# A change to a kernel

A Trainium2 kernel in raw Bass. Each change is traced through the code before it is run; then its result is given, and at the end why.

## The inputs

The reference program's inputs, by name, type and shape:

~~~text
x: float32 [16, 128, 1024]
ctx_4096: float32 [16, 128, 1024]
g_xattn: float32 [1]
g_ffn: float32 [1]
L0_ffn_router_weight: float32 [64, 1024]
L0_ffn_router_bias: float32 [64]
L0_ffn_expert_bias: float32 [64, 1024]
~~~

## The kernel

This version passes the check below. Parts that the changes do not touch are left out, as marked.

~~~python
from contextlib import ExitStack
import concourse.bass as bass
from concourse import mybir
F32 = mybir.dt.float32
ALU = mybir.AluOpType
ACT = mybir.ActivationFunctionType
AX_X = mybir.AxisListType.X
P = 128
HEADS = 8
TOP = 8
EPS = 1e-5
HALF = 512
UNROLL = 4
RING = 4
def flamingo_block(nc, x, ctx_in, g_xattn, g_ffn, router_w, router_b, expert_b, out):
    B, C, N = x.shape
    E = router_w.shape[0]
    DH = C // HEADS
    CH = N // P
    HC = HALF // P
    CT = 32
    TILES = C // CT
    KVN = CT + 1
    AW = C + HEADS
    GROUPS = [(0, 3), (3, 6), (6, 8)]
    ROOT = float(N) ** 0.5
    FIRST, LOOPS = 2, (B - 5) // UNROLL
    LAST = FIRST + LOOPS * UNROLL
    X, Y, Z = B - 3, B - 2, B - 1
    assert C == P and N == 2 * HALF and CH == 8 and B % RING == 0
    with ExitStack() as stack:
        def sb(name, shape):
            return stack.enter_context(nc.sbuf_tensor(name, shape, F32))
        def bank(name):
            return stack.enter_context(nc.psum_tensor(name, [P, HALF], F32))
        def sem(name):
            return stack.enter_context(nc.semaphore(name))
        x_in = sb("x_in", [P, RING, N])
        c_in = sb("c_in", [P, RING, N])
        x1 = sb("x1", [P, RING, N])
        y = sb("y", [P, 2, N])
        pT = sb("pT", [P, 2, CH, C])
        yT = sb("yT", [P, 2, CH, TILES, KVN])
        q = sb("q", [P, 2, N])
        W = sb("W", [P, 2, AW])
        att = sb("att", [P, 2, CH, C])
        x1T = sb("x1T", [P, 2, CH, C])
        wT = sb("wT", [E, 2, C])
        x_copy = sb("x_copy", [P, N])
        x_squares = sb("x_squares", [P, N])
        squares = sb("squares", [P, N])
        xsum = sb("xsum", [P, RING])
        nm1 = sb("nm1", [P, RING])
        var1 = sb("var1", [P, RING])
# ... lines 55 to 70 left out
        tot = sb("tot", [P, RING])
        rtot = sb("rtot", [P, RING])
        score = sb("score", [P, 2, E])
        top8 = sb("top8", [P, 2, TOP])
        rest = sb("rest", [P, 2, E])
        wx = sb("wx", [P, 2, E])
        wsum = sb("wsum", [P, RING])
        gain = sb("gain", [P, RING])
        A = sb("A", [P, RING])
        shift = sb("shift", [P, RING])
        ident = sb("ident", [P, P])
        fold = sb("fold", [2 * E, E])
        mask = sb("mask", [P, HEADS, DH])
# ... lines 84 to 88 left out
        gf = sb("gf", [P, 1])
        rb = sb("rb", [P, E])
        rw = sb("rw", [E, N])
        rwc = sb("rwc", [E, N])
        rwT = sb("rwT", [P, CH, E])
        rw_stats = sb("rw_stats", [E, 2, 6])
        rw_mv = sb("rw_mv", [E, 2])
        eb_raw = sb("eb_raw", [E, N])
        eb = sb("eb", [E, N])
        turn = [bank("turn0"), bank("turn1")]
        attp = [bank("attp0"), bank("attp1")]
        back = [bank("back0"), bank("back1")]
        mixp = [back[0], bank("mix1")]
        small = bank("small")
        kvp = small[:, 0:KVN]
        wT_p = small[0:E, E:E + C]
        parts_p = small[:, E + C:E + 2 * C]
        logit_p = small[:, E + 2 * C:2 * E + 2 * C]
        wT_last = [attp[1][0:E, 0:C], attp[0][0:E, 0:C]]
        mix_last = [turn[0], turn[1]]
        x_loaded = [sem(f"x_loaded{s}") for s in range(RING)]
        c_loaded = [sem(f"c_loaded{s}") for s in range(RING)]
        stored = [sem(f"stored{s}") for s in range(RING)]
        small_loaded = sem("small_loaded")
        w_loaded = sem("w_loaded")
        zeros_set = sem("zeros_set")
        ident_set = sem("ident_set")
        consts_set = sem("consts_set")
        gates_set = sem("gates_set")
        rw_step = sem("rw_step")
        rw_turned = sem("rw_turned")
        tables_set = sem("tables_set")
        maxed = sem("maxed")
        negated = sem("negated")
        gm_set = sem("gm_set")
        y_turned = sem("y_turned")
        y_taken = sem("y_taken")
        kv_done = sem("kv_done")
        rS_set = sem("rS_set")
# ... lines 128 to 139 left out
        added = sem("added")
        nm2_set = sem("nm2_set")
# ... lines 142 to 151 left out
        e_set = sem("e_set")
        rtot_set = sem("rtot_set")
        score_set = sem("score_set")
        top8_set = sem("top8_set")
        rest_set = sem("rest_set")
        kept = sem("kept")
        gain_set = sem("gain_set")
        shift_set = sem("shift_set")
        rescaled = sem("rescaled")
        w_turned = sem("w_turned")
        wT_set = sem("wT_set")
        mixed = sem("mixed")
        finished = sem("finished")
        block = stack.enter_context(nc.Block())
        def steps(eng, start, step, finish):
            start()
            for i in range(1, FIRST):
                step(i, i, i)
            with eng.Fori(0, LOOPS) as j:
                for k in range(FIRST, FIRST + UNROLL):
                    step(j * UNROLL + k, k, None)
            for i in range(LAST, B - 1):
                step(i, i, i)
            finish()
        def alone(eng, semaphore, value):
            count = value if isinstance(value, int) else eng.to_reg(value)
            eng.wait_ge(consts_set, 1)
            eng.wait_ge(semaphore, count)
        def load_count(t, s):
            return (t - s) * (16 // RING) + 16
        def has(known, off):
            return known is None or 0 <= known + off < B
        @block.sync
        def _(sp):
            def load(ring, src, t, s, done):
                sp.dma_start(ring[:, s, :], src[t]).then_inc(done[s], 16)
            load(c_in, ctx_in, 0, 0, c_loaded)
            load(x_in, x, 0, 0, x_loaded)
            sp.dma_start(gx_raw[:, :], g_xattn.rearrange("(a b) -> a b", a=1).broadcast_to([P, 1])).then_inc(small_loaded, 16)
            sp.dma_start(gf_raw[:, :], g_ffn.rearrange("(a b) -> a b", a=1).broadcast_to([P, 1])).then_inc(small_loaded, 16)
            sp.dma_start(rb[:, :], router_b.rearrange("(a b) -> a b", a=1).broadcast_to([P, E])).then_inc(small_loaded, 16)
            load(c_in, ctx_in, 1, 1, c_loaded)
            sp.dma_start(rw[:, :], router_w).then_inc(w_loaded, 16)
            sp.dma_start(eb_raw[:, :], expert_b).then_inc(w_loaded, 16)
            load(x_in, x, 1, 1, x_loaded)
            for t in (2, 3):
                load(c_in, ctx_in, t, t, c_loaded)
                load(x_in, x, t, t, x_loaded)
            for s in range(RING):
                sp.sem_inc(stored[s], 16)
            def load_c(t, s):
                sp.wait_ge(negated, t - RING + 1)
                load(c_in, ctx_in, t, s, c_loaded)
            def load_x(t, s):
                sp.wait_ge(added, 2 * (t - RING) + 2)
                load(x_in, x, t, s, x_loaded)
            def store(t, s):
                sp.wait_ge(finished, 2 * t + 2)
                sp.dma_start(out[t], x1[:, s, :]).then_inc(stored[s], 16)
            SP_LOOPS = (B - 7 - FIRST) // UNROLL
            for i in range(-3, FIRST):
# ... lines 213 to 231 left out
            for s in range(RING):
                sp.wait_ge(stored[s], 16 * (1 + B // RING + (s == Z % RING)))
        @block.gpsimd
        def _(pool):
            nc.gpsimd.memset(ident[:, :], 0.0).then_inc(zeros_set, 1)
            nc.gpsimd.memset(mask[:, :, :], 1.0).then_inc(zeros_set, 1)
            nc.gpsimd.memset(W[:, :, C:AW], 1.0).then_inc(zeros_set, 1)
            nc.gpsimd.memset(half_neg[:, :], -0.5).then_inc(zeros_set, 1)
            nc.gpsimd.memset(yT[:, :, :, :, CT:KVN], 1.0).then_inc(zeros_set, 1)
            nc.gpsimd.memset(fold[:, :], 0.0).then_inc(zeros_set, 1)
            pool.wait_ge(zeros_set, 6)
            nc.gpsimd.affine_select(out=ident[:, :], in_=ident[:, :], compare_op=ALU.not_equal, fill=1.0,
                                    base=0, pattern=[[-1, P]], channel_multiplier=1).then_inc(ident_set, 1)
            nc.gpsimd.affine_select(out=mask[:, :, :], in_=mask[:, :, :], compare_op=ALU.is_ge, fill=0.0,
                                    base=0, pattern=[[-DH, HEADS], [0, DH]], channel_multiplier=1).then_inc(zeros_set, 1)
            nc.gpsimd.affine_select(out=W[:, :, C:AW], in_=W[:, :, C:AW], compare_op=ALU.is_ge, fill=0.0,
                                    base=0, pattern=[[0, 2], [-DH, HEADS]], channel_multiplier=1).then_inc(zeros_set, 1)
            nc.gpsimd.affine_select(out=fold[:, :], in_=fold[:, :], compare_op=ALU.not_equal, fill=1.0,
                                    base=0, pattern=[[-1, E]], channel_multiplier=1).then_inc(zeros_set, 1)
            pool.wait_ge(zeros_set, 9)
            nc.gpsimd.affine_select(out=mask[:, :, :], in_=mask[:, :, :], compare_op=ALU.is_ge, fill=0.0,
                                    base=DH - 1, pattern=[[DH, HEADS], [0, DH]], channel_multiplier=-1).then_inc(zeros_set, 1)
            nc.gpsimd.affine_select(out=W[:, :, C:AW], in_=W[:, :, C:AW], compare_op=ALU.is_ge, fill=0.0,
                                    base=DH - 1, pattern=[[0, 2], [DH, HEADS]], channel_multiplier=-1).then_inc(zeros_set, 1)
            nc.gpsimd.affine_select(out=fold[:, :], in_=fold[:, :], compare_op=ALU.not_equal, fill=1.0,
                                    base=-E, pattern=[[-1, E]], channel_multiplier=1).then_inc(zeros_set, 1)
            pool.wait_ge(zeros_set, 12)
            nc.gpsimd.tensor_copy(mask[0:1, 0:1, 0:1], mask[0:1, 0:1, 0:1]).then_inc(consts_set, 1)
            def negate(t, s):
                alone(pool, maxed, t + 1)
                nc.gpsimd.tensor_scalar(y[:, s % 2, :], c_in[:, s, :], -1.0, m[:, s:s + 1],
                                        ALU.mult, ALU.add).then_inc(negated, 1)
            def gated_max(t, s):
                nc.gpsimd.tensor_scalar(gm[:, s:s + 1], m[:, s:s + 1], gx[:, 0:1], 1.0,
                                        ALU.mult, ALU.mult).then_inc(gm_set, 1)
            def x_mean(t, s):
                alone(pool, x_summed, t + 1)
                nc.gpsimd.tensor_scalar(nm1[:, s:s + 1], xsum[:, s:s + 1], -1.0 / (N * ROOT), 0.0,
                                        ALU.mult, ALU.add).then_inc(nm1_set, 1)
            def x_scale(t, s):
                alone(pool, x_squared, t + 1)
                nc.gpsimd.tensor_scalar(ve1[:, s:s + 1], var1[:, s:s + 1], EPS, 1.0,
                                        ALU.add, ALU.mult).then_inc(ve1_set, 1)
                alone(pool, ve1_set, t + 1)
                nc.gpsimd.tensor_tensor(r1[:, s:s + 1], ve1[:, s:s + 1], half_neg[:, :], ALU.pow).then_inc(r1_set, 1)
                alone(pool, r1_set, t + 1)
                nc.gpsimd.tensor_scalar(nb1[:, s:s + 1], nm1[:, s:s + 1], r1[:, s:s + 1], ROOT,
                                        ALU.mult, ALU.mult).then_inc(nb1_set, 1)
            def x1_mean(t, s):
                alone(pool, added, 2 * t + 2)
                nc.gpsimd.tensor_scalar(nm2[:, s:s + 1], rowsum[:, s, 0:1], rowsum[:, s, 1:2], -1.0 / (N * ROOT),
                                        ALU.add, ALU.mult).then_inc(nm2_set, 1)
            def x1_scale(t, s):
                alone(pool, squared, t + 1)
                nc.gpsimd.tensor_scalar(ve2[:, s:s + 1], var2[:, s:s + 1], EPS, 1.0,
                                        ALU.add, ALU.mult).then_inc(ve2_set, 1)
                alone(pool, ve2_set, t + 1)
                nc.gpsimd.tensor_tensor(r2[:, s:s + 1], ve2[:, s:s + 1], half_neg[:, :], ALU.pow).then_inc(r2_set, 1)
            def gains(t, s):
                alone(pool, kept, t + 1)
                nc.gpsimd.tensor_scalar(gain[:, s:s + 1], wsum[:, s:s + 1], r2[:, s:s + 1], gf[:, 0:1],
                                        ALU.mult, ALU.mult).then_inc(gain_set, 1)
                alone(pool, gain_set, t + 1)
                nc.gpsimd.tensor_scalar(shift[:, s:s + 1], nm2[:, s:s + 1], gain[:, s:s + 1], ROOT,
                                        ALU.mult, ALU.mult).then_inc(shift_set, 1)
                nc.gpsimd.tensor_scalar(A[:, s:s + 1], gain[:, s:s + 1], 1.0, 1.0,
                                        ALU.mult, ALU.add).then_inc(shift_set, 1)
            def rescale(t, s, cols=slice(0, N)):
                alone(pool, shift_set, 2 * t + 2)
                pool.wait_ge(squared, t + 1)
                pool.wait_ge(x1_turned, 2 * t + 2)
                nc.gpsimd.tensor_scalar(x1[:, s, cols], x1[:, s, cols], A[:, s:s + 1], shift[:, s:s + 1],
                                        ALU.mult, ALU.add).then_inc(rescaled, 1)
            def start():
                negate(0, 0)
                x_mean(0, 0)
                x_scale(0, 0)
                pool.wait_ge(gates_set, 2)
                gated_max(0, 0)
                negate(1, 1)
                gated_max(1, 1)
                x_mean(1, 1)
                alone(pool, y_turned, 2)
                negate(2, 2)
                gated_max(2, 2)
                x_scale(1, 1)
                x_mean(2, 2)
                alone(pool, y_turned, 4)
                negate(3, 3)
                gated_max(3, 3)
                x_scale(2, 2)
                x1_mean(0, 0)
                x1_scale(0, 0)
                x_mean(3, 3)
            def step(i, k, known):
                x1_mean(i, k % RING)
                if has(known, 2):
                    x_scale(i + 2, (k + 2) % RING)
                gains(i - 1, (k - 1) % RING)
                if has(known, 3):
                    alone(pool, y_turned, 2 * i + 4)
                    negate(i + 3, (k + 3) % RING)
                    gated_max(i + 3, (k + 3) % RING)
                rescale(i - 1, (k - 1) % RING)
                x1_scale(i, k % RING)
                if has(known, 3):
                    x_mean(i + 3, (k + 3) % RING)
            def finish():
                x1_mean(Z, Z % RING)
                gains(Y, Y % RING)
                x1_scale(Z, Z % RING)
                rescale(Y, Y % RING)
                gains(Z, Z % RING)
                rescale(Z, Z % RING, slice(HALF, N))
            steps(pool, start, step, finish)
        @block.scalar
        def _(act):
            def gates():
                act.wait_ge(small_loaded, 48)
                nc.scalar.activation(gx[:, :], gx_raw[:, :], ACT.Tanh).then_inc(gates_set, 1)
                nc.scalar.activation(gf[:, :], gf_raw[:, :], ACT.Tanh).then_inc(gates_set, 1)
            def query(t, s):
                act.wait_ge(nb1_set, t + 1)
                nc.scalar.activation(q[:, s % 2, :], x_in[:, s, :], ACT.Exp, bias=nb1[:, s:s + 1],
                                     scale=r1[:, s:s + 1]).then_inc(q_set, 1)
            def expert_exp(t, s):
                act.wait_ge(nmax_set, t + 1)
                nc.scalar.activation(e[:, s % 2, :], lg[:, s % 2, :], ACT.Exp, bias=nmax[:, s:s + 1],
                                     accum_out=tot[:, s:s + 1]).then_inc(e_set, 1)
            def take_x1(t, s):
                for h in range(2):
                    act.wait_ge(x1_turned, 2 * t + h + 1)
                    nc.scalar.copy(x1T[:, s % 2, HC * h:HC * h + HC, :],
                                   turn[h][:, :].rearrange("p (c n) -> p c n", c=HC)).then_inc(x1T_set, 1)
            def take_parts(t, s):
                act.wait_ge(parts_done, t + 1)
                nc.scalar.copy(parts[:, :], parts_p).then_inc(parts_set, 1)
            def take_w(t, s, src=wT_p):
                act.wait_ge(w_turned, t + 1)
                nc.scalar.copy(wT[:, s % 2, :], src).then_inc(wT_set, 1)
            def take_y(t, s, h):
                src = turn[h][:, :].rearrange("p (c n) -> p c n", c=HC)
                act.wait_ge(y_turned, 2 * t + h + 1)
                nc.scalar.activation(pT[:, s % 2, HC * h:HC * h + HC, :], src, ACT.Exp, scale=-1.0).then_inc(y_taken, 1)
                nc.scalar.copy(yT[:, s % 2, HC * h:HC * h + HC, :, 0:CT],
                               turn[h][:, :].rearrange("p (c t n) -> p c t n", c=HC, t=TILES)).then_inc(y_taken, 1)
            def x_sum(t, s):
                act.wait_ge(x_loaded[s], load_count(t, s))
                nc.scalar.activation(x_copy[:, :], x_in[:, s, :], ACT.Copy,
                                     accum_out=xsum[:, s:s + 1]).then_inc(x_summed, 1)
            def x_square(t, s):
                act.wait_ge(nm1_set, t + 1)
                nc.scalar.activation(x_squares[:, :], x_in[:, s, :], ACT.Square, bias=nm1[:, s:s + 1], scale=1.0 / ROOT,
                                     accum_out=var1[:, s:s + 1]).then_inc(x_squared, 1)
            def square(t, s):
                act.wait_ge(nm2_set, t + 1)
                nc.scalar.activation(squares[:, :], x1[:, s, :], ACT.Square, bias=nm2[:, s:s + 1], scale=1.0 / ROOT,
                                     accum_out=var2[:, s:s + 1]).then_inc(squared, 1)
            def rescale_half(t, s):
                act.wait_ge(shift_set, 2 * t + 2)
                nc.scalar.activation(x1[:, s, 0:HALF], x1[:, s, 0:HALF], ACT.Identity, bias=shift[:, s:s + 1],
                                     scale=A[:, s:s + 1]).then_inc(rescaled, 1)
            def start():
                x_sum(0, 0)
                gates()
                x_square(0, 0)
                take_y(0, 0, 0)
                take_y(0, 0, 1)
                query(0, 0)
                x_sum(1, 1)
                take_y(1, 1, 0)
                take_y(1, 1, 1)
                x_square(1, 1)
                x_sum(2, 2)
                query(1, 1)
                act.wait_ge(kv_done, 1)
                take_y(2, 2, 0)
                take_y(2, 2, 1)
                x_square(2, 2)
                take_x1(0, 0)
                square(0, 0)
                x_sum(3, 3)
            def step(i, k, known):
                take_parts(i - 1, (k - 1) % RING)
                act.wait_ge(attended, 3 * i)
                query(i + 1, (k + 1) % RING)
                if has(known, 2):
                    act.wait_ge(kv_done, i + 1)
                    take_y(i + 2, (k + 2) % RING, 0)
                expert_exp(i - 1, (k - 1) % RING)
                if has(known, 2):
                    take_y(i + 2, (k + 2) % RING, 1)
                    x_square(i + 2, (k + 2) % RING)
                take_x1(i, k % RING)
                take_w(i - 1, (k - 1) % RING)
                square(i, k % RING)
                if has(known, 3):
                    x_sum(i + 3, (k + 3) % RING)
            def finish():
                take_parts(Y, Y % RING)
                expert_exp(Y, Y % RING)
                take_x1(Z, Z % RING)
                square(Z, Z % RING)
                take_parts(Z, Z % RING)
                take_w(Y, Y % RING, wT_last[0])
                expert_exp(Z, Z % RING)
                take_w(Z, Z % RING, wT_last[1])
                rescale_half(Z, Z % RING)
            steps(act, start, step, finish)
        @block.vector
        def _(dve):
            def gate_mask():
                dve.wait_ge(consts_set, 1)
                dve.wait_ge(gates_set, 2)
                nc.vector.tensor_scalar(maskg[:, :], mask[:, :, :].rearrange("p h d -> p (h d)"), gx[:, 0:1], -1.0,
                                        ALU.mult, ALU.mult).then_inc(tables_set, 1)
            def router_centre():
                dve.wait_ge(w_loaded, 32)
                for h in range(2):
                    nc.vector.bn_stats(rw_stats[:, h, :], rw[:, HALF * h:HALF * h + HALF]).then_inc(rw_step, 1)
                dve.wait_ge(rw_step, 2)
                nc.vector.bn_aggr(rw_mv[:, :], rw_stats[:, :, :]).then_inc(rw_step, 1)
                dve.wait_ge(rw_step, 3)
                nc.vector.tensor_scalar(rwc[:, :], rw[:, :], rw_mv[:, 0:1], None, ALU.subtract).then_inc(rw_step, 1)
                nc.vector.tensor_scalar(eb[:, :], eb_raw[:, :], gf[0:E, 0:1], None, ALU.mult).then_inc(tables_set, 1)
            def router_take():
                dve.wait_ge(rw_turned, 1)
                nc.vector.tensor_copy(rwT[:, :, :], mixp[1][:, 0:CH * E].rearrange("p (c e) -> p c e", c=CH)
                                      ).then_inc(tables_set, 1)
            def sums(g):
                a, b = GROUPS[g]
                return attp[g % 2][:, 0:(b - a) * AW].rearrange("p (c w) -> p c w", c=b - a)
            def invert(t, s, g):
                a, b = GROUPS[g]
                dve.wait_ge(attended, 3 * t + g + 1)
                nc.vector.reciprocal(rG[:, s % 2, a:b, :], sums(g)[:, :, C:AW]).then_inc(rG_set, 1)
            def divide(t, s, g):
                a, b = GROUPS[g]
                dve.wait_ge(rG_set, 3 * t + g + 1)
                nc.vector.tensor_tensor(att[:, s % 2, a:b, :].rearrange("p c (h d) -> p c h d", h=HEADS),
                                        sums(g)[:, :, 0:C].rearrange("p c (h d) -> p c h d", h=HEADS),
                                        rG[:, s % 2, a:b, :].unsqueeze(3).broadcast_to([P, b - a, HEADS, DH]),
                                        ALU.mult).then_inc(divided, 1)
            def add(t, s, h):
                cols = slice(HALF * h, HALF * h + HALF)
                if h == 0:
                    dve.wait_ge(stored[s], load_count(t, s))
                    dve.wait_ge(gm_set, t + 1)
                dve.wait_ge(turned_back, 2 * t + h + 1)
                nc.vector.scalar_tensor_tensor(out=x1[:, s, cols], in0=x_in[:, s, cols], scalar=gm[:, s:s + 1],
                                               in1=back[h][:, :], op0=ALU.add, op1=ALU.add,
                                               accum_out=rowsum[:, s, h:h + 1]).then_inc(added, 1)
            def final(t, s, h, parts=1, mixp=mixp):
                cols = slice(HALF * h, HALF * h + HALF)
                if h == 0:
                    dve.wait_ge(rescaled, t + parts)
                dve.wait_ge(mixed, 2 * t + h + 1)
                nc.vector.tensor_tensor(x1[:, s, cols], mixp[h][:, :], x1[:, s, cols], ALU.add).then_inc(finished, 1)
            def ctx_max(t, s):
                dve.wait_ge(c_loaded[s], load_count(t, s))
                nc.vector.tensor_reduce(m[:, s:s + 1], c_in[:, s, :], AX_X, ALU.max).then_inc(maxed, 1)
            def invert_kv(t, s):
                dve.wait_ge(kv_done, t + 1)
                nc.vector.reciprocal(rS[:, s % 2:s % 2 + 1], kvp[:, CT:KVN]).then_inc(rS_set, 1)
            def weights(t, s):
                dve.wait_ge(rS_set, t + 1)
                nc.vector.scalar_tensor_tensor(out=W[:, s % 2, 0:C].rearrange("p (t n) -> p t n", t=TILES),
                                               in0=kvp[:, 0:CT].unsqueeze(1).broadcast_to([P, TILES, CT]),
                                               scalar=rS[:, s % 2:s % 2 + 1],
                                               in1=maskg[:, :].rearrange("p (t n) -> p t n", t=TILES),
                                               op0=ALU.mult, op1=ALU.mult).then_inc(W_set, 1)
            def logits(t, s):
                dve.wait_ge(logits_done, t + 1)
                dve.wait_ge(r2_set, t + 1)
                nc.vector.scalar_tensor_tensor(out=lg[:, s % 2, :], in0=logit_p, scalar=r2[:, s:s + 1],
                                               in1=rb[:, :], op0=ALU.mult, op1=ALU.add).then_inc(lg_set, 1)
            def logit_max(t, s):
                dve.wait_ge(lg_set, t + 1)
                nc.vector.tensor_reduce(nmax[:, s:s + 1], lg[:, s % 2, :], AX_X, ALU.max,
                                        negate=True).then_inc(nmax_set, 1)
            def invert_total(t, s):
                dve.wait_ge(e_set, t + 1)
                nc.vector.reciprocal(rtot[:, s:s + 1], tot[:, s:s + 1]).then_inc(rtot_set, 1)
            def scores(t, s):
                dve.wait_ge(rtot_set, t + 1)
                nc.vector.tensor_scalar(score[:, s % 2, :], e[:, s % 2, :], rtot[:, s:s + 1], None,
                                        ALU.mult).then_inc(score_set, 1)
            def find_top(t, s):
                alone(dve, score_set, t + 1)
                nc.vector.max(top8[:, s % 2, :], score[:, s % 2, :]).then_inc(top8_set, 1)
            def drop_top(t, s):
                alone(dve, top8_set, t + 1)
                nc.vector.match_replace(rest[:, s % 2, :], top8[:, s % 2, :], score[:, s % 2, :], 0.0).then_inc(rest_set, 1)
            def keep_top(t, s):
                dve.wait_ge(rest_set, t + 1)
                nc.vector.scalar_tensor_tensor(out=wx[:, s % 2, :], in0=score[:, s % 2, :], scalar=1.0,
                                               in1=rest[:, s % 2, :], op0=ALU.mult, op1=ALU.subtract,
                                               accum_out=wsum[:, s:s + 1]).then_inc(kept, 1)
            def start():
                ctx_max(0, 0)
                gate_mask()
                ctx_max(1, 1)
                router_centre()
                invert_kv(0, 0)
                weights(0, 0)
                ctx_max(2, 2)
                invert(0, 0, 0)
                invert(0, 0, 1)
                divide(0, 0, 0)
                divide(0, 0, 1)
                router_take()
                invert(0, 0, 2)
                invert_kv(1, 1)
                divide(0, 0, 2)
                weights(1, 1)
                ctx_max(3, 3)
                add(0, 0, 0)
                add(0, 0, 1)
            def step(i, k, known):
                b, f, c, n = k % RING, (k - 1) % RING, (k - 2) % RING, (k + 1) % RING
                invert(i, b, 0)
                invert(i, b, 1)
                divide(i, b, 0)
                divide(i, b, 1)
                if has(known, -2):
                    final(i - 2, c, 0)
                invert(i, b, 2)
                divide(i, b, 2)
                logits(i - 1, f)
                logit_max(i - 1, f)
                add(i, b, 0)
                invert_total(i - 1, f)
                add(i, b, 1)
                scores(i - 1, f)
                invert_kv(i + 1, n)
                find_top(i - 1, f)
                weights(i + 1, n)
                drop_top(i - 1, f)
                keep_top(i - 1, f)
                if has(known, 3):
                    ctx_max(i + 3, (k + 3) % RING)
                if has(known, -2):
                    final(i - 2, c, 1)
            def finish():
                x_, y_, z = X % RING, Y % RING, Z % RING
                invert(Z, z, 0)
                invert(Z, z, 1)
                divide(Z, z, 0)
                divide(Z, z, 1)
                final(X, x_, 0)
                invert(Z, z, 2)
                divide(Z, z, 2)
                logits(Y, y_)
                logit_max(Y, y_)
                add(Z, z, 0)
                invert_total(Y, y_)
                add(Z, z, 1)
                scores(Y, y_)
                find_top(Y, y_)
                drop_top(Y, y_)
                keep_top(Y, y_)
                final(X, x_, 1)
                logits(Z, z)
                logit_max(Z, z)
                final(Y, y_, 0)
                invert_total(Z, z)
                scores(Z, z)
                find_top(Z, z)
                drop_top(Z, z)
                keep_top(Z, z)
                final(Y, y_, 1)
                final(Z, z, 0, 2, mix_last)
                final(Z, z, 1, 2, mix_last)
            steps(dve, start, step, finish)
        @block.tensor
        def _(pe):
            pe.wait_ge(ident_set, 1)
            def turn_y(t, s):
                pe.wait_ge(negated, t + 1)
                for h in range(2):
                    for j in range(HC):
                        col = HALF * h + P * j
                        last = nc.tensor.transpose(turn[h][:, P * j:P * j + P], y[:, s % 2, col:col + P], ident[:, :])
                    last.then_inc(y_turned, 1)
            def kvs(t, s):
                for ch in range(CH):
                    if ch % HC == 0:
                        pe.wait_ge(y_taken, 4 * t + 2 * (ch // HC) + 2)
                    for g in range(TILES):
                        rows = slice(CT * g, CT * g + CT)
                        last = nc.tensor.matmul(kvp[rows, :], pT[:, s % 2, ch, rows], yT[:, s % 2, ch, g, :],
                                                start=(ch == 0), stop=(ch == CH - 1))
                last.then_inc(kv_done, 1)
            def attend(t, s, g):
                a, b = GROUPS[g]
                for ch in range(a, b):
                    o = (ch - a) * AW
                    last = nc.tensor.matmul(attp[g % 2][:, o:o + AW], q[:, s % 2, P * ch:P * ch + P],
                                            W[:, s % 2, :], start=True, stop=True)
                last.then_inc(attended, 1)
            def first_attend(t, s):
                pe.wait_ge(q_set, t + 1)
                pe.wait_ge(W_set, t + 1)
                attend(t, s, 0)
            def centred_turn():
                pe.wait_ge(rw_step, 4)
                for ch in range(CH):
                    last = nc.tensor.transpose(mixp[1][:, E * ch:E * ch + E], rwc[:, P * ch:P * ch + P],
                                               ident[0:E, 0:E])
                last.then_inc(rw_turned, 1)
            def turn_back(t, s, h):
                pe.wait_ge(divided, 3 * t + 2 + h)
                for j in range(HC):
                    last = nc.tensor.transpose(back[h][:, P * j:P * j + P], att[:, s % 2, HC * h + j, :], ident[:, :])
                last.then_inc(turned_back, 1)
            def turn_x1(t, s):
                for h in range(2):
                    pe.wait_ge(added, 2 * t + h + 1)
                    for j in range(HC):
                        col = HALF * h + P * j
                        last = nc.tensor.transpose(turn[h][:, P * j:P * j + P], x1[:, s, col:col + P], ident[:, :])
                    last.then_inc(x1_turned, 1)
            def route(t, s):
                for ch in range(CH):
                    if ch % HC == 0:
                        pe.wait_ge(x1T_set, 2 * t + ch // HC + 1)
                    odd = ch % 2
                    last = nc.tensor.matmul(parts_p[E * odd:E * odd + E, :], rwT[:, ch, :], x1T[:, s % 2, ch, :],
                                            start=(ch < 2), stop=(ch >= CH - 2))
                last.then_inc(parts_done, 1)
            def fold_parts(t, s):
                pe.wait_ge(parts_set, t + 1)
                nc.tensor.matmul(logit_p, parts[:, :], fold[:, :], start=True, stop=True).then_inc(logits_done, 1)
            def turn_w(t, s, dst=wT_p):
                alone(pe, kept, t + 1)
                nc.tensor.transpose(dst, wx[:, s % 2, :], ident[:, :]).then_inc(w_turned, 1)
            def mix(t, s, h, mixp=mixp):
                pe.wait_ge(wT_set, t + 1)
                nc.tensor.matmul(mixp[h][:, :], wT[:, s % 2, :], eb[:, HALF * h:HALF * h + HALF],
                                 start=True, stop=True).then_inc(mixed, 1)
            def start():
                turn_y(0, 0)
                kvs(0, 0)
                turn_y(1, 1)
                first_attend(0, 0)
                attend(0, 0, 1)
                centred_turn()
                pe.wait_ge(y_taken, 8)
                turn_y(2, 2)
                pe.wait_ge(divided, 1)
                attend(0, 0, 2)
                kvs(1, 1)
                turn_back(0, 0, 0)
                turn_back(0, 0, 1)
                pe.wait_ge(y_taken, 12)
                turn_x1(0, 0)
                first_attend(1, 1)
                attend(1, 1, 1)
                pe.wait_ge(tables_set, 3)
                route(0, 0)
            def step(i, k, known):
                b, f, c, n = k % RING, (k - 1) % RING, (k - 2) % RING, (k + 1) % RING
                pe.wait_ge(divided, 3 * i + 1)
                attend(i, b, 2)
                fold_parts(i - 1, f)
                if has(known, 2):
                    pe.wait_ge(x1T_set, 2 * i)
                    turn_y(i + 2, (k + 2) % RING)
                if has(known, -2):
                    pe.wait_ge(finished, 2 * i - 3)
                turn_back(i, b, 0)
                pe.wait_ge(added, 2 * i)
                turn_back(i, b, 1)
                pe.wait_ge(lg_set, i)
                kvs(i + 1, n)
                if has(known, -2):
                    if has(known, -3):
                        pe.wait_ge(finished, 2 * i - 4)
                    mix(i - 2, c, 1)
                if has(known, 2):
                    pe.wait_ge(y_taken, 4 * i + 12)
                turn_x1(i, b)
                turn_w(i - 1, f)
                pe.wait_ge(divided, 3 * i + 3)
                first_attend(i + 1, n)
                attend(i + 1, n, 1)
                pe.wait_ge(added, 2 * i + 1)
                mix(i - 1, f, 0)
                pe.wait_ge(wT_set, i)
                route(i, b)
            def finish():
                x_, y_, z = X % RING, Y % RING, Z % RING
                pe.wait_ge(divided, 3 * Z + 1)
                attend(Z, z, 2)
                fold_parts(Y, y_)
                pe.wait_ge(finished, 2 * X + 1)
                turn_back(Z, z, 0)
                turn_back(Z, z, 1)
                pe.wait_ge(finished, 2 * X)
                mix(X, x_, 1)
                pe.wait_ge(x1T_set, 2 * Z)
                turn_x1(Z, z)
                pe.wait_ge(lg_set, Y + 1)
                route(Z, z)
                pe.wait_ge(divided, 3 * Z + 3)
                turn_w(Y, y_, wT_last[0])
                fold_parts(Z, z)
                mix(Y, y_, 0)
                pe.wait_ge(finished, 2 * X + 2)
                mix(Y, y_, 1)
                turn_w(Z, z, wT_last[1])
                pe.wait_ge(x1T_set, 2 * Z + 2)
                mix(Z, z, 0, mix_last)
                mix(Z, z, 1, mix_last)
            steps(pe, start, step, finish)
_INS = ['x', 'ctx_4096', 'g_xattn', 'g_ffn', 'L0_ffn_router_weight', 'L0_ffn_router_bias', 'L0_ffn_expert_bias']
_OUT = ((16, 128, 1024), 'float32')
def kernel(**inputs):
# ... lines 750 to 755 left out
    for name in _INS:
        a = _np.ascontiguousarray(inputs[name])
        arrays[f"in_{name}_dram"] = a
        args.append(nc.dram_tensor(f"in_{name}_dram", a.shape, _mybir.dt.from_np(a.dtype), kind="ExternalInput").ap())
    shape, dtype = _OUT
    args.append(nc.dram_tensor("out_dram", shape, _mybir.dt.from_np(_np.dtype(dtype)), kind="ExternalOutput").ap())
# ... lines 762 to 765 left out
~~~

## The check

Each version is built for the chip and then run in the instruction-level simulator with its race detector on. The run must end, and the outputs must be finite and agree with the reference within bounds. A version can fail by a data race, a semaphore race, a deadlock, NaN or inf, wrong values, a read of memory that it has not written, or a refusal by the build. The simulator fills memory that was never written with NaN and refuses most reads of bytes that still belong to an earlier tile.

## Change 1, to the kernel above

~~~diff
--- before.py
+++ after.py
@@ -2,6 +2,7 @@
 import concourse.bass as bass
 from concourse import mybir
 F32 = mybir.dt.float32
+BF16 = mybir.dt.bfloat16
 ALU = mybir.AluOpType
 ACT = mybir.ActivationFunctionType
 AX_X = mybir.AxisListType.X
@@ -27,10 +28,10 @@
     FIRST, LOOPS = 2, (B - 5) // UNROLL
     LAST = FIRST + LOOPS * UNROLL
     X, Y, Z = B - 3, B - 2, B - 1
-    assert C == P and N == 2 * HALF and CH == 8 and B % RING == 0
+    assert C == P and 2 * E == P and N == 2 * HALF and CH == 8 and B % RING == 0
     with ExitStack() as stack:
-        def sb(name, shape):
-            return stack.enter_context(nc.sbuf_tensor(name, shape, F32))
+        def sb(name, shape, dtype=F32):
+            return stack.enter_context(nc.sbuf_tensor(name, shape, dtype))
         def bank(name):
             return stack.enter_context(nc.psum_tensor(name, [P, HALF], F32))
         def sem(name):
@@ -45,7 +46,8 @@
         W = sb("W", [P, 2, AW])
         att = sb("att", [P, 2, CH, C])
         x1T = sb("x1T", [P, 2, CH, C])
-        wT = sb("wT", [E, 2, C])
+        wx_parts = sb("wx_parts", [P, 2, 4, E], BF16)
+        wT = sb("wT", [2 * E, 2, 2, C], BF16)
         x_copy = sb("x_copy", [P, N])
         x_squares = sb("x_squares", [P, N])
         squares = sb("squares", [P, N])
@@ -74,6 +76,7 @@
         top8 = sb("top8", [P, 2, TOP])
         rest = sb("rest", [P, 2, E])
         wx = sb("wx", [P, 2, E])
+        wx_rest = sb("wx_rest", [P, E])
         wsum = sb("wsum", [P, RING])
         gain = sb("gain", [P, RING])
         A = sb("A", [P, RING])
@@ -93,18 +96,23 @@
         rwT = sb("rwT", [P, CH, E])
         rw_stats = sb("rw_stats", [E, 2, 6])
         rw_mv = sb("rw_mv", [E, 2])
-        eb_raw = sb("eb_raw", [E, N])
-        eb = sb("eb", [E, N])
+        eb_raw = sb("eb_raw", [2 * E, N])
+        eb = sb("eb", [2 * E, N])
+        eb_rest = sb("eb_rest", [2 * E, N])
+        eb_high = sb("eb_high", [2 * E, N], BF16)
+        eb_mid = sb("eb_mid", [2 * E, N], BF16)
+        eb_high_low = sb("eb_high_low", [2 * E, N], BF16)
+        ident16 = sb("ident16", [P, P], BF16)
         turn = [bank("turn0"), bank("turn1")]
         attp = [bank("attp0"), bank("attp1")]
         back = [bank("back0"), bank("back1")]
         mixp = [back[0], bank("mix1")]
         small = bank("small")
         kvp = small[:, 0:KVN]
-        wT_p = small[0:E, E:E + C]
-        parts_p = small[:, E + C:E + 2 * C]
-        logit_p = small[:, E + 2 * C:2 * E + 2 * C]
-        wT_last = [attp[1][0:E, 0:C], attp[0][0:E, 0:C]]
+        parts_p = small[:, E:E + C]
+        logit_p = small[:, E + C:2 * E + C]
+        wT_p = mixp[1][:, 0:2 * C]
+        wT_last = [attp[1][:, 0:2 * C], attp[0][:, 0:2 * C]]
         mix_last = [turn[0], turn[1]]
         x_loaded = [sem(f"x_loaded{s}") for s in range(RING)]
         c_loaded = [sem(f"c_loaded{s}") for s in range(RING)]
@@ -118,6 +126,7 @@
         rw_step = sem("rw_step")
         rw_turned = sem("rw_turned")
         tables_set = sem("tables_set")
+        eb_step = sem("eb_step")
         maxed = sem("maxed")
         negated = sem("negated")
         gm_set = sem("gm_set")
@@ -155,6 +164,7 @@
         top8_set = sem("top8_set")
         rest_set = sem("rest_set")
         kept = sem("kept")
+        wx_split = sem("wx_split")
         gain_set = sem("gain_set")
         shift_set = sem("shift_set")
         rescaled = sem("rescaled")
@@ -192,7 +202,8 @@
             sp.dma_start(rb[:, :], router_b.rearrange("(a b) -> a b", a=1).broadcast_to([P, E])).then_inc(small_loaded, 16)
             load(c_in, ctx_in, 1, 1, c_loaded)
             sp.dma_start(rw[:, :], router_w).then_inc(w_loaded, 16)
-            sp.dma_start(eb_raw[:, :], expert_b).then_inc(w_loaded, 16)
+            for k in range(2):
+                sp.dma_start(eb_raw[E * k:E * k + E, :], expert_b).then_inc(w_loaded, 16)
             load(x_in, x, 1, 1, x_loaded)
             for t in (2, 3):
                 load(c_in, ctx_in, t, t, c_loaded)
@@ -255,7 +266,9 @@
                                     base=DH - 1, pattern=[[0, 2], [DH, HEADS]], channel_multiplier=-1).then_inc(zeros_set, 1)
             nc.gpsimd.affine_select(out=fold[:, :], in_=fold[:, :], compare_op=ALU.not_equal, fill=1.0,
                                     base=-E, pattern=[[-1, E]], channel_multiplier=1).then_inc(zeros_set, 1)
-            pool.wait_ge(zeros_set, 12)
+            pool.wait_ge(ident_set, 1)
+            nc.gpsimd.tensor_copy(ident16[:, :], ident[:, :]).then_inc(zeros_set, 1)
+            pool.wait_ge(zeros_set, 13)
             nc.gpsimd.tensor_copy(mask[0:1, 0:1, 0:1], mask[0:1, 0:1, 0:1]).then_inc(consts_set, 1)
             def negate(t, s):
                 alone(pool, maxed, t + 1)
@@ -302,6 +315,21 @@
                 pool.wait_ge(x1_turned, 2 * t + 2)
                 nc.gpsimd.tensor_scalar(x1[:, s, cols], x1[:, s, cols], A[:, s:s + 1], shift[:, s:s + 1],
                                         ALU.mult, ALU.add).then_inc(rescaled, 1)
+            def split_high():
+                pool.wait_ge(eb_step, 1)
+                nc.gpsimd.tensor_copy(eb_high[:, :], eb[:, :]).then_inc(eb_step, 1)
+            def split_rest():
+                pool.wait_ge(eb_step, 2)
+                nc.gpsimd.tensor_tensor(eb_rest[:, :], eb[:, :], eb_high[:, :], ALU.subtract).then_inc(eb_step, 1)
+            def split_mid():
+                pool.wait_ge(eb_step, 3)
+                nc.gpsimd.tensor_copy(eb_mid[:, :], eb_rest[:, :]).then_inc(eb_step, 1)
+            def split_low():
+                pool.wait_ge(eb_step, 4)
+                nc.gpsimd.tensor_tensor(eb_high_low[:, :], eb_rest[:, :], eb_mid[:, :], ALU.subtract).then_inc(eb_step, 1)
+                pool.wait_ge(eb_step, 5)
+                nc.gpsimd.tensor_copy(eb_high_low[0:E, :], eb_high[0:E, :]).then_inc(eb_step, 1)
+                pool.wait_ge(eb_step, 6)
             def start():
                 negate(0, 0)
                 x_mean(0, 0)
@@ -316,6 +344,8 @@
                 gated_max(2, 2)
                 x_scale(1, 1)
                 x_mean(2, 2)
+                split_high()
+                split_rest()
                 alone(pool, y_turned, 4)
                 negate(3, 3)
                 gated_max(3, 3)
@@ -323,6 +353,8 @@
                 x1_mean(0, 0)
                 x1_scale(0, 0)
                 x_mean(3, 3)
+                split_mid()
+                split_low()
             def step(i, k, known):
                 x1_mean(i, k % RING)
                 if has(known, 2):
@@ -368,7 +400,7 @@
                 nc.scalar.copy(parts[:, :], parts_p).then_inc(parts_set, 1)
             def take_w(t, s, src=wT_p):
                 act.wait_ge(w_turned, t + 1)
-                nc.scalar.copy(wT[:, s % 2, :], src).then_inc(wT_set, 1)
+                nc.scalar.copy(wT[:, s % 2, :, :], src.rearrange("p (k c) -> p k c", k=2)).then_inc(wT_set, 1)
             def take_y(t, s, h):
                 src = turn[h][:, :].rearrange("p (c n) -> p c n", c=HC)
                 act.wait_ge(y_turned, 2 * t + h + 1)
@@ -423,10 +455,10 @@
                     take_y(i + 2, (k + 2) % RING, 1)
                     x_square(i + 2, (k + 2) % RING)
                 take_x1(i, k % RING)
-                take_w(i - 1, (k - 1) % RING)
                 square(i, k % RING)
                 if has(known, 3):
                     x_sum(i + 3, (k + 3) % RING)
+                take_w(i - 1, (k - 1) % RING)
             def finish():
                 take_parts(Y, Y % RING)
                 expert_exp(Y, Y % RING)
@@ -446,14 +478,14 @@
                 nc.vector.tensor_scalar(maskg[:, :], mask[:, :, :].rearrange("p h d -> p (h d)"), gx[:, 0:1], -1.0,
                                         ALU.mult, ALU.mult).then_inc(tables_set, 1)
             def router_centre():
-                dve.wait_ge(w_loaded, 32)
+                dve.wait_ge(w_loaded, 48)
                 for h in range(2):
                     nc.vector.bn_stats(rw_stats[:, h, :], rw[:, HALF * h:HALF * h + HALF]).then_inc(rw_step, 1)
                 dve.wait_ge(rw_step, 2)
                 nc.vector.bn_aggr(rw_mv[:, :], rw_stats[:, :, :]).then_inc(rw_step, 1)
                 dve.wait_ge(rw_step, 3)
                 nc.vector.tensor_scalar(rwc[:, :], rw[:, :], rw_mv[:, 0:1], None, ALU.subtract).then_inc(rw_step, 1)
-                nc.vector.tensor_scalar(eb[:, :], eb_raw[:, :], gf[0:E, 0:1], None, ALU.mult).then_inc(tables_set, 1)
+                nc.vector.tensor_scalar(eb[:, :], eb_raw[:, :], gf[:, 0:1], None, ALU.mult).then_inc(eb_step, 1)
             def router_take():
                 dve.wait_ge(rw_turned, 1)
                 nc.vector.tensor_copy(rwT[:, :, :], mixp[1][:, 0:CH * E].rearrange("p (c e) -> p c e", c=CH)
@@ -527,6 +559,21 @@
                 nc.vector.scalar_tensor_tensor(out=wx[:, s % 2, :], in0=score[:, s % 2, :], scalar=1.0,
                                                in1=rest[:, s % 2, :], op0=ALU.mult, op1=ALU.subtract,
                                                accum_out=wsum[:, s:s + 1]).then_inc(kept, 1)
+            def split_high(t, s):
+                dve.wait_ge(kept, t + 1)
+                nc.vector.tensor_copy(wx_parts[:, s % 2, 0:4:3, :],
+                                      wx[:, s % 2, :].unsqueeze(1).broadcast_to([P, 2, E])).then_inc(wx_split, 1)
+            def split_rest(t, s):
+                dve.wait_ge(wx_split, 4 * t + 1)
+                nc.vector.tensor_tensor(wx_rest[:, :], wx[:, s % 2, :], wx_parts[:, s % 2, 0, :],
+                                        ALU.subtract).then_inc(wx_split, 1)
+            def split_mid(t, s):
+                dve.wait_ge(wx_split, 4 * t + 2)
+                nc.vector.tensor_copy(wx_parts[:, s % 2, 1, :], wx_rest[:, :]).then_inc(wx_split, 1)
+            def split_low(t, s):
+                dve.wait_ge(wx_split, 4 * t + 3)
+                nc.vector.tensor_tensor(wx_parts[:, s % 2, 2, :], wx_rest[:, :], wx_parts[:, s % 2, 1, :],
+                                        ALU.subtract).then_inc(wx_split, 1)
             def start():
                 ctx_max(0, 0)
                 gate_mask()
@@ -553,9 +600,9 @@
                 invert(i, b, 1)
                 divide(i, b, 0)
                 divide(i, b, 1)
+                invert(i, b, 2)
                 if has(known, -2):
                     final(i - 2, c, 0)
-                invert(i, b, 2)
                 divide(i, b, 2)
                 logits(i - 1, f)
                 logit_max(i - 1, f)
@@ -568,10 +615,14 @@
                 weights(i + 1, n)
                 drop_top(i - 1, f)
                 keep_top(i - 1, f)
+                split_high(i - 1, f)
+                split_rest(i - 1, f)
+                if has(known, -2):
+                    final(i - 2, c, 1)
+                split_mid(i - 1, f)
                 if has(known, 3):
                     ctx_max(i + 3, (k + 3) % RING)
-                if has(known, -2):
-                    final(i - 2, c, 1)
+                split_low(i - 1, f)
             def finish():
                 x_, y_, z = X % RING, Y % RING, Z % RING
                 invert(Z, z, 0)
@@ -590,6 +641,10 @@
                 find_top(Y, y_)
                 drop_top(Y, y_)
                 keep_top(Y, y_)
+                split_high(Y, y_)
+                split_rest(Y, y_)
+                split_mid(Y, y_)
+                split_low(Y, y_)
                 final(X, x_, 1)
                 logits(Z, z)
                 logit_max(Z, z)
@@ -599,6 +654,10 @@
                 find_top(Z, z)
                 drop_top(Z, z)
                 keep_top(Z, z)
+                split_high(Z, z)
+                split_rest(Z, z)
+                split_mid(Z, z)
+                split_low(Z, z)
                 final(Y, y_, 1)
                 final(Z, z, 0, 2, mix_last)
                 final(Z, z, 1, 2, mix_last)
@@ -663,12 +722,20 @@
                 pe.wait_ge(parts_set, t + 1)
                 nc.tensor.matmul(logit_p, parts[:, :], fold[:, :], start=True, stop=True).then_inc(logits_done, 1)
             def turn_w(t, s, dst=wT_p):
-                alone(pe, kept, t + 1)
-                nc.tensor.transpose(dst, wx[:, s % 2, :], ident[:, :]).then_inc(w_turned, 1)
+                pe.wait_ge(wx_split, 4 * t + 4)
+                for k in range(2):
+                    last = nc.tensor.matmul(dst[:, C * k:C * k + C],
+                                            wx_parts[:, s % 2, 2 * k:2 * k + 2, :].rearrange("p k e -> p (k e)"),
+                                            ident16[:, :], start=True, stop=True)
+                last.then_inc(w_turned, 1)
             def mix(t, s, h, mixp=mixp):
-                pe.wait_ge(wT_set, t + 1)
-                nc.tensor.matmul(mixp[h][:, :], wT[:, s % 2, :], eb[:, HALF * h:HALF * h + HALF],
-                                 start=True, stop=True).then_inc(mixed, 1)
+                cols = slice(HALF * h, HALF * h + HALF)
+                if h == 0:
+                    pe.wait_ge(wT_set, t + 1)
+                nc.tensor.matmul(mixp[h][:, :], wT[:, s % 2, 0, :], eb_high[:, cols], start=True, stop=False)
+                nc.tensor.matmul(mixp[h][:, :], wT[:, s % 2, 0, :], eb_mid[:, cols], start=False, stop=False)
+                nc.tensor.matmul(mixp[h][:, :], wT[:, s % 2, 1, :], eb_high_low[:, cols],
+                                 start=False, stop=True).then_inc(mixed, 1)
             def start():
                 turn_y(0, 0)
                 kvs(0, 0)
@@ -687,13 +754,18 @@
                 turn_x1(0, 0)
                 first_attend(1, 1)
                 attend(1, 1, 1)
-                pe.wait_ge(tables_set, 3)
+                pe.wait_ge(tables_set, 2)
                 route(0, 0)
             def step(i, k, known):
                 b, f, c, n = k % RING, (k - 1) % RING, (k - 2) % RING, (k + 1) % RING
                 pe.wait_ge(divided, 3 * i + 1)
                 attend(i, b, 2)
                 fold_parts(i - 1, f)
+                if has(known, -2):
+                    if known == 2 or known is None and k == 2:
+                        pe.wait_ge(eb_step, 6)
+                    pe.wait_ge(added, 2 * i - 1)
+                    mix(i - 2, c, 0)
                 if has(known, 2):
                     pe.wait_ge(x1T_set, 2 * i)
                     turn_y(i + 2, (k + 2) % RING)
@@ -705,29 +777,27 @@
                 pe.wait_ge(lg_set, i)
                 kvs(i + 1, n)
                 if has(known, -2):
-                    if has(known, -3):
-                        pe.wait_ge(finished, 2 * i - 4)
                     mix(i - 2, c, 1)
                 if has(known, 2):
                     pe.wait_ge(y_taken, 4 * i + 12)
                 turn_x1(i, b)
-                turn_w(i - 1, f)
                 pe.wait_ge(divided, 3 * i + 3)
                 first_attend(i + 1, n)
                 attend(i + 1, n, 1)
-                pe.wait_ge(added, 2 * i + 1)
-                mix(i - 1, f, 0)
-                pe.wait_ge(wT_set, i)
                 route(i, b)
+                if has(known, -2):
+                    pe.wait_ge(finished, 2 * i - 2)
+                turn_w(i - 1, f)
             def finish():
                 x_, y_, z = X % RING, Y % RING, Z % RING
                 pe.wait_ge(divided, 3 * Z + 1)
                 attend(Z, z, 2)
                 fold_parts(Y, y_)
+                pe.wait_ge(added, 2 * Y + 1)
+                mix(X, x_, 0)
                 pe.wait_ge(finished, 2 * X + 1)
                 turn_back(Z, z, 0)
                 turn_back(Z, z, 1)
-                pe.wait_ge(finished, 2 * X)
                 mix(X, x_, 1)
                 pe.wait_ge(x1T_set, 2 * Z)
                 turn_x1(Z, z)
~~~

### Trace

1. The diff, hunk by hunk.
- `BF16`, `sb` takes a dtype; the assert adds `2 * E == P`, so E = 64.
- New SBUF: `wx_parts` [128,2,4,64] bf16, `wT` [128,2,2,128] bf16, `wx_rest`, `eb_raw`/`eb`/`eb_rest` on 128 partitions, `eb_high`/`eb_mid`/`eb_high_low`, `ident16`.
- PSUM: `parts_p` = small[64:192], `logit_p` = small[192:256], `wT_p` moves to `mixp[1][:, 0:256]`, `wT_last` widens.
- New semaphores `eb_step`, `wx_split`.
- SP: `eb_raw` is loaded twice, `w_loaded` total 48.
- Pool: `ident16` copy, `zeros_set` 13; four `split_*` of `eb`.
- ACT: `take_w` copies 256 columns and moves to the end of `step`.
- DVE: waits `w_loaded` 48; the `eb` write increments `eb_step`, not `tables_set`; four `split_*` of `wx`; `invert(i,b,2)` and `final(i-2,c,1)` move.
- PE: `turn_w` is two bf16 matmuls waiting on `wx_split`; `mix` is three matmuls; `tables_set` 2; `mix(.,0)` moves to the top of the step; `pe.wait_ge(wT_set, i)` before `route` and two `finished` waits are removed; `finish` gains `mix(X,0)`.

2. Setup counts. `w_loaded`: rw 16 + 2×16 = 48, the full total. `zeros_set`: 6+3+3+1 = 13; the copy reads `ident` after `ident_set` 1. `tables_set`: `gate_mask` and `router_take` give 2. `eb_step`: DVE 1, Pool 2..6, each after a wait for the previous value. `gf` is read on 128 partitions after `gates_set` 2 in `gate_mask`. PE waits `eb_step` 6 at k == 2, before `mix(0,0)` at i = 2. PE reads `ident16` after `wx_split` 4, behind DVE's `consts_set` wait, which follows `zeros_set` 13. All counts agree.

3. Values. `wx_parts` = [high, mid, low, high]. `wT[.,0]` rows = high;mid, `wT[.,1]` rows = low;high. Products: (high+mid)·eb_high + (high+mid)·eb_mid + low·eb_high (rows 0:64 overwritten with `eb_high`) + high·eb_low. That is the split product up to negligible terms. Matmul outputs are fp32 into PSUM, operands bf16 on both sides, K = 128; `start=True` only opens each group. GpSimd touches SBUF only.

4. Bank `mix1`, now also `wT_p`. PE step i: `mix(i-2,1)` writes, DVE `final(i-2,1)` reads and raises `finished` to 2(i-2)+2 = 2i-2, `turn_w(i-1)` waits `finished` 2i-2. ACT `take_w(i-1)` reads and raises `wT_set` to i; the next writer `mix(i-1,1)` in step i+1 follows `mix(i-1,0)`, which waits `wT_set` i. At i = 1, `turn_w(0)` follows `tables_set` 2, so `router_take` has read. In `finish`, `mix(X,1)` follows `wT_set` 14, and `mix(Y,1)` waits `finished` 28. The bank is ordered throughout.

5. Bank `back0` = `mixp[0]`. Step i: `mix(i-2,0)` waits `added` 2i-1, raised by `add(i-1,0)`, the last reader. `turn_back(i,0)` waits `finished` 2i-3 = `final(i-2,0)`. Finish: `mix(X,0)` waits `added` 29 = `add(14,0)`; `turn_back(Z,0)` waits `finished` 27. `mix(Y,0)` follows `turn_x1(Z)`, which waits `added` 31 and 32. `mixed` order stays (t,0),(t,1), matching 2t+h+1.

6. Deadlock? DVE step i: `final(i-2,0)` needs `mix(i-2,0)`, which needs `divided` 3i+1 (earlier on DVE), `parts_set` i, `added` 2i-1 and `wT_set` i-1 (ACT end of step i-1, from `turn_w(i-2)` at PE end of step i-1, from DVE splits of step i-1). `final(i-2,1)` needs `mix(i-2,1)`, after `kvs(i+1)` and `lg_set` i, earlier on DVE. `turn_w(i-1)` needs `wx_split` 4i, `split_low` at DVE's step end; `ctx_max(i+3)` before it waits a load whose own wait is on `negated`. ACT `take_parts(i)` needs `route(i)`, issued before `turn_w(i-1)`. No cycle shows in the printed lines; the SP loop order is left out.

7. `wx`, `wx_rest`, `wx_parts` reuse. `split_high(t)` overwrites the slot read by `turn_w(t-2)`; chain: `kept` t+1 ← `logits_done` t+1 ← `fold_parts(t)`, a matmul issued after `turn_w(t-2)`. The Trainium skill, PSUM — Partial Sum Buffer, states that matmuls complete in program order. `split_rest(t)` waits `wx_split` 4t+1, which includes `split_low(t-1)` at 4t. `wT` slot: `take_w(t)` waits `w_turned` t+1, issued after both `mix(t-2,.)`. These close.

8. The removed `pe.wait_ge(wT_set, i)` before `route(i)`. `route(i)` writes `parts_p` in bank `small`, all 128 partitions (two halves of 64). Did the wait carry more than the `wT_p` read? Old chain: `wT_set` i ← `take_w(i-1)` ← `turn_w(i-1)` ← `kept` i. Readers of `small`: `take_parts(i-1)` (ACT), `logits(i-1)`, `invert_kv(i+1)`, `weights(i+1)` (DVE). `fold_parts(i-1)` waits `parts_set` i. `kvs(i+1)` waits `lg_set` i. `first_attend(i+1)` waits `W_set` i+2, raised by `weights(i+1)`, which waited `rS_set`. All readers are done before `route(i)`. In `finish`, `route(Z)` waits `lg_set` 15 and the last `weights(15)` was awaited in step 14. The next PE writes to `small`, `fold_parts(i)` and `kvs(i+2)`, wait `parts_set` i+1 and `lg_set` i+1. ACT `take_parts(i)` against DVE: `weights(i+1)` precedes `route(i)`, `logits(i)` follows `fold_parts(i)`. Closed.

9. The moved `invert(i,b,2)`: it waits `attended` 3i+3 and reads `attp0`, right after `divide(i,1)`, which reads `attp1`. PE writes `attp0` next only after `divided` 3i+3. `rG` group 2 was last read by `divide(i-2,2)`, long complete through `added`. `attend(i,2)` needs only `divided` 3i+1.

10. `wT_last` in `finish`. `turn_w(Y)` writes `attp1`, `turn_w(Z)` writes `attp0`, both after `divided` 48. ACT reads each after `w_turned` 15 and 16. `mix(Y,0)` waits `wT_set` 15, `mix(Z,0)` 16. `w_turned` count: `turn_w(0..13)` in steps 1..14, then 14, 15. `turn_w(Z)` needs `wx_split` 64, issued on DVE before `final(Y,1)`; `logits(Z)` needs `fold_parts(Z)` after `turn_w(Y)`, whose splits precede `final(X,1)` and need only `kept` 15. No cycle.

11. Moved `take_w` and `final` against other waits. `square(i)` waits `nm2_set`, unchanged. Pool `split_low` rewrites `eb_high_low[0:E]` after `eb_step` 5. `eb_step` has one outstanding increment at every wait. The trailing Pool wait for 6 is met by its own copy.

12. Space. Growth per partition: `eb_rest` 4 KiB, three bf16 tables 6 KiB, `wx_parts` 1 KiB, `wx_rest` and `ident16` 0.5 KiB; `wT` stays 1 KiB; about 11.5 KiB. Large printed tiles: three rings 48, `y`,`pT`,`q`,`att`,`x1T` 40, `yT` 8.25, three scratch 12, `rw`,`rwc`,`eb_raw`,`eb` 16, `rwT` 2, `W` 1: about 128 KiB, so roughly 145 KiB after, well under 208; some allocations are left out.

13. Weighing. No printed access lacks an order, counts match, and the split arithmetic keeps near-fp32 accuracy. The riskiest new access is `turn_w(i-1)` writing bank `mix1` between `final(i-2,1)` and `mix(i-1,1)`, closed by `pe.wait_ge(finished, 2 * i - 2)` and by the `wT_set` wait in `mix(.,0)`. Residual risk lies in builder checks on the strided bf16 operands and the loop semaphore expressions. The version is expected to pass.

Verdict before the run: it passes the check (chance of passing: 72 in 100).

### Result

The version passed the check.

## Why change 1 passed

A near version failed with a data race:

~~~text
RaceCondition: Serialization hazard (Pool instruction with Q7 core 0 reading SBUF partitions 64-79 then Pool instruction with Q7 core 4 reading SBUF partitions 64-79): the earlier instruction is Pool instruction #49 and engine Pool is only synchronized with Pool instructions through #48 when the current instruction issues; two Q7 cores both reading, or both writing, the same 16 SBUF partitions at the same time can corrupt data and hang the Pool engine (seen on trn2 hardware). Make the Pool engine wait for the earlier instruction's completion before it issues the current one.
Earlier instruction:
[cut]
~~~

From that version to this one:

~~~diff
--- before.py
+++ after.py
@@ -325,9 +325,10 @@
                 pool.wait_ge(eb_step, 3)
                 nc.gpsimd.tensor_copy(eb_mid[:, :], eb_rest[:, :]).then_inc(eb_step, 1)
+            def split_low():
+                pool.wait_ge(eb_step, 4)
+                nc.gpsimd.tensor_tensor(eb_high_low[:, :], eb_rest[:, :], eb_mid[:, :], ALU.subtract).then_inc(eb_step, 1)
+                pool.wait_ge(eb_step, 5)
                 nc.gpsimd.tensor_copy(eb_high_low[0:E, :], eb_high[0:E, :]).then_inc(eb_step, 1)
-            def split_low():
-                pool.wait_ge(eb_step, 5)
-                nc.gpsimd.tensor_tensor(eb_high_low[E:2 * E, :], eb_rest[E:2 * E, :], eb_mid[E:2 * E, :],
-                                        ALU.subtract).then_inc(eb_step, 1)
+                pool.wait_ge(eb_step, 6)
             def start():
                 negate(0, 0)
~~~

The fragile place is the Pool split of `eb`, where `eb_high_low` needs different contents in rows 0:64 and 64:128. The rule comes from the message: two Q7 cores must not both read, or both write, the same 16 SBUF partitions at once. Cores are counted from the operand's start partition. The Trainium skill, GPSIMD Engine Reference, adds that consecutive Pool instructions are no barrier between cores.

The near version subtracted on `eb_rest[E:2 * E, :]` and `eb_mid[E:2 * E, :]`. With E = 64, core 0 reads partitions 64-79 there. No other Pool instruction has an operand that starts at partition 64, so this is the earlier instruction of the message. No wait followed it. The next Pool instruction in program order, `x1_mean(1, 1)` on 128 partitions, waits only on `consts_set` and `added`, and its core 4 reads partitions 64-79.

This version subtracts on `eb_high_low[:, :]`, waits `eb_step` 5, then overwrites `eb_high_low[0:E, :]`. Every Pool compute operand starts at partition 0, so each group of 16 partitions stays with one core. The added `pool.wait_ge(eb_step, 6)` also holds the next instruction until the split completes. Either measure alone: not run.

On PE, `pe.wait_ge(finished, 2 * i - 2)` and the `wT_set` wait in `mix` order the shared bank `mix1`. The pass comes from the simulator; the chip: not run.

The trace in hindsight. Steps 4, 5 and 8 decided the PSUM side; their counts (`finished` 27 and 28, `added` 29, `wT_set` 14) hold. The risk that the near version exposed was not examined: steps 2 and 11 ordered the Pool splits by `eb_step` alone, never checked start partitions, and treated the trailing wait for 6 only as satisfiable. Step 13 therefore named bank `mix1` as the riskiest access and left out the Pool split. Step 6 rested on the left-out SP loop and step 12 on left-out allocations. The result settles both for the checker, along with step 13's doubts on the strided bf16 operands and the loop semaphore expressions.

To carry over. When a change adds Pool compute instructions that fill part of a tile's partitions, check each operand's start partition. If one does not start at 0, check that a wait on completion separates it from the Pool instructions before and after it that touch partitions it covers, even in other tensors.
